# Rescheduling the second network's score dot products and its final ELU addition across the Vector engine's steps of a phase-0 window

A Trainium2 kernel in raw Bass, reviewed for correctness before it was run.

## The reference

~~~python
import numpy as np
import jax
import jax.numpy as jnp
def _softmax(x, axis=-1):
    return jax.nn.softmax(x, axis=axis)
def _gelu(x):
    return jax.nn.gelu(x, approximate=True)
def _silu(x):
    return jax.nn.silu(x)
def _sigmoid(x):
    return jax.nn.sigmoid(x)
def _layernorm(x, axis=-1, eps=1e-05):
    m = jnp.mean(x, axis=axis, keepdims=True)
    v = jnp.var(x, axis=axis, keepdims=True)
    return (x - m) / jnp.sqrt(v + eps)
def _scatter_add(tgt, idx, src, axis=0):
    return tgt.at[idx].add(src)
def _segment_sum(src, seg, n):
    return jax.ops.segment_sum(src, seg, n)
kernel_name = 'mk_adj_preln_d2_adj_r2_7c07cb'
def setup_inputs(seed: int=0):
    np.random.seed(seed)
    _w = jnp.asarray
    def _rec_inputs():
        import jax
        import jax.numpy as jnp
        _gk = jax.random.key(seed)
        x = -0.0002928 + 1 * jax.random.normal(jax.random.fold_in(_gk, 1), (128, 128, 256), jnp.float32)
        _a = jax.random.bernoulli(jax.random.fold_in(_gk, 2), 0.0625, (128, 128, 128))
        adj = _a.astype(jnp.int32)
        return (x, adj)
    x, adj = _rec_inputs()
    def _L0_gnn_setup():
        import jax, jax.numpy as jnp
        import numpy as np
        L = 3
        D = 256
        B, N = (8, 512)
        EPS = 1e-05
        def layernorm(x, gamma, beta):
            mu = jnp.mean(x, axis=-1, keepdims=True)
            var = jnp.var(x, axis=-1, keepdims=True)
            return (x - mu) * jax.lax.rsqrt(var + EPS) * gamma + beta
        key = jax.random.key(seed)
        ks = jax.random.split(key, 12)
        s = 1.0 / np.sqrt(D)
        node_features = jax.random.normal(ks[0], (B, N, D), dtype=jnp.float32)
        adjacency_matrix = jax.random.randint(ks[1], (B, N, N), 0, 2, dtype=jnp.int32)
        return {'node_features': node_features, 'adjacency_matrix': adjacency_matrix, 'attn_w': jax.random.normal(ks[2], (L, 2 * D), dtype=jnp.float32) * (1.0 / np.sqrt(2 * D)), 'attn_b': jax.random.normal(ks[3], (L,), dtype=jnp.float32) * 0.01, 'W1': jax.random.normal(ks[4], (L, D, 4 * D), dtype=jnp.float32) * s, 'b1': jnp.zeros((L, 4 * D), dtype=jnp.float32), 'W2': jax.random.normal(ks[5], (L, 4 * D, D), dtype=jnp.float32) * (1.0 / np.sqrt(4 * D)), 'b2': jnp.zeros((L, D), dtype=jnp.float32), 'g1': jnp.ones((L, D), dtype=jnp.float32), 'beta1': jnp.zeros((L, D), dtype=jnp.float32), 'g2': jnp.ones((L, D), dtype=jnp.float32), 'beta2': jnp.zeros((L, D), dtype=jnp.float32)}
    _L0_gnn_all = _L0_gnn_setup()
    _L0_gnn_in = {k: v for k, v in _L0_gnn_all.items() if k in ('attn_w', 'attn_b', 'W1', 'b1', 'W2', 'b2', 'g1', 'beta1', 'g2', 'beta2')}
    del _L0_gnn_all
    def _L1_gnn_setup():
        import jax, jax.numpy as jnp
        import numpy as np
        ALPHA = 0.2
        NEG_INF = -1000000000.0
        key = jax.random.key(seed)
        k1, k2, k3, k4, k5 = jax.random.split(key, 5)
        B, N, F_IN, F_OUT = (16, 512, 256, 256)
        graph_input = jax.random.normal(k1, (B, N, F_IN), dtype=jnp.float32)
        adj = jax.random.randint(k2, (B, N, N), 0, 2, dtype=jnp.int32)
        W = jax.random.normal(k3, (F_OUT, F_IN), dtype=jnp.float32) * (1.414 / np.sqrt(F_IN))
        a1 = jax.random.normal(k4, (F_OUT, 1), dtype=jnp.float32) * 0.1
        a2 = jax.random.normal(k5, (F_OUT, 1), dtype=jnp.float32) * 0.1
        return {'graph_input': graph_input, 'adj': adj, 'W': W, 'a1': a1, 'a2': a2}
    _L1_gnn_all = _L1_gnn_setup()
    _L1_gnn_in = {k: v for k, v in _L1_gnn_all.items() if k in ('W', 'a1', 'a2')}
    del _L1_gnn_all
    return {'x': x, 'adj': adj, 'L0_gnn_attn_w': _L0_gnn_in['attn_w'], 'L0_gnn_attn_b': _L0_gnn_in['attn_b'], 'L0_gnn_W1': _L0_gnn_in['W1'], 'L0_gnn_b1': _L0_gnn_in['b1'], 'L0_gnn_W2': _L0_gnn_in['W2'], 'L0_gnn_b2': _L0_gnn_in['b2'], 'L0_gnn_g1': _L0_gnn_in['g1'], 'L0_gnn_beta1': _L0_gnn_in['beta1'], 'L0_gnn_g2': _L0_gnn_in['g2'], 'L0_gnn_beta2': _L0_gnn_in['beta2'], 'L1_gnn_W': _L1_gnn_in['W'], 'L1_gnn_a1': _L1_gnn_in['a1'], 'L1_gnn_a2': _L1_gnn_in['a2']}
def reference(x, adj, L0_gnn_attn_w, L0_gnn_attn_b, L0_gnn_W1, L0_gnn_b1, L0_gnn_W2, L0_gnn_b2, L0_gnn_g1, L0_gnn_beta1, L0_gnn_g2, L0_gnn_beta2, L1_gnn_W, L1_gnn_a1, L1_gnn_a2):
    import jax
    import jax.numpy as jnp
    def _L0_gnn_ref(node_features, adjacency_matrix, attn_w, attn_b, W1, b1, W2, b2, g1, beta1, g2, beta2):
        import jax, jax.numpy as jnp
        import numpy as np
        L = 3
        D = 256
        B, N = (8, 512)
        EPS = 1e-05
        def layernorm(x, gamma, beta):
            mu = jnp.mean(x, axis=-1, keepdims=True)
            var = jnp.var(x, axis=-1, keepdims=True)
            return (x - mu) * jax.lax.rsqrt(var + EPS) * gamma + beta
        n = adjacency_matrix.shape[-1]
        mask = adjacency_matrix.astype(jnp.float32) + jnp.eye(n, dtype=jnp.float32) > 0
        x = node_features
        d = x.shape[-1]
        for l in range(attn_w.shape[0]):
            si = x @ attn_w[l, :d]
            sj = x @ attn_w[l, d:]
            scores = si[:, :, None] + sj[:, None, :] + attn_b[l]
            scores = jnp.where(scores >= 0, scores, 0.2 * scores)
            scores = jnp.where(mask, scores, -jnp.inf)
            attn = jax.nn.softmax(scores, axis=-1)
            agg = jnp.einsum('bij,bjd->bid', attn, x)
            h = layernorm(x + agg, g1[l], beta1[l])
            ff = jax.nn.gelu(h @ W1[l] + b1[l], approximate=False) @ W2[l] + b2[l]
            x = layernorm(h + ff, g2[l], beta2[l])
        return x
    def _L1_gnn_ref(graph_input, adj, W, a1, a2):
        import jax, jax.numpy as jnp
        import numpy as np
        ALPHA = 0.2
        NEG_INF = -1000000000.0
        h = jnp.einsum('bnf,of->bno', graph_input, W)
        f1 = h @ a1
        f2 = h @ a2
        e = f1 + jnp.swapaxes(f2, 1, 2)
        e = jax.nn.leaky_relu(e, negative_slope=ALPHA)
        scores = jnp.where(adj == 0, NEG_INF, e)
        attn = jax.nn.softmax(scores, axis=2)
        h_prime = jnp.einsum('bnm,bmf->bnf', attn, graph_input)
        return jax.nn.elu(h_prime)
    h = jnp.maximum(_layernorm(x, axis=-1), 0.0)
    x = x + _L0_gnn_ref(h, adj, L0_gnn_attn_w, L0_gnn_attn_b, L0_gnn_W1, L0_gnn_b1, L0_gnn_W2, L0_gnn_b2, L0_gnn_g1, L0_gnn_beta1, L0_gnn_g2, L0_gnn_beta2)
    h = jnp.maximum(_layernorm(x, axis=-1), 0.0)
    x = x + _L1_gnn_ref(h, adj, L1_gnn_W, L1_gnn_a1, L1_gnn_a2)
    return x
_drawn_inputs = setup_inputs
def setup_inputs(seed=0):
    import zlib
    import numpy as np
    out = dict(_drawn_inputs(seed))
    spreads = {'L0_gnn_b1': (0.0, 0.1),
     'L0_gnn_b2': (0.0, 0.1),
     'L0_gnn_g1': (1.0, 0.2),
     'L0_gnn_beta1': (0.0, 0.1),
     'L0_gnn_g2': (1.0, 0.2),
     'L0_gnn_beta2': (0.0, 0.1)}
    factors = {'L0_gnn_attn_b': 64.0}
    for name, (base, spread) in spreads.items():
        noise = np.random.default_rng([zlib.crc32(name.encode()), seed]).standard_normal(out[name].shape)
        drawn = base * np.exp(spread * noise) if base else spread * noise
        out[name] = jnp.asarray(drawn.astype(out[name].dtype))
    for name, factor in factors.items():
        out[name] = (out[name] * factor).astype(out[name].dtype)
    return out
~~~

## The kernel before

This version passed the check below.

Parts that the change does not touch are left out, as marked.

~~~python
from contextlib import ExitStack
import concourse.bass as bass
from concourse import mybir
ALU = mybir.AluOpType
ACT = mybir.ActivationFunctionType
AX_X = mybir.AxisListType.X
F32 = mybir.dt.float32
F16 = mybir.dt.float16
BF16 = mybir.dt.bfloat16
I32 = mybir.dt.int32
P = 128
EPS = 1e-5
SLOPE = 0.2
BIG = float(2.0 ** 100)
WSCALE = 64.0
LEAST = -3.0e38
GB = 4
SLOTS = 4
FIRST = -3
def graph_networks_kernel(nc, x, adj, attn_w, attn_b, W1, b1, W2, b2, g1, beta1, g2, beta2,
                          L1_W, L1_a1, L1_a2, out):
    B, NODES, D = x.shape
    L = attn_w.shape[0]
    F = W1.shape[2]
    assert NODES == P and D == 2 * P and F % P == 0 and B % (GB * SLOTS) == 0
    KD = D // P
    MF = F // P
    T = GB * P
    PER = L * SLOTS
    ITERS = B // (GB * SLOTS)
    STAGES = ITERS * PER
    GROUPS = ITERS * SLOTS
    LAG1 = PER - 2
    assert L == 3 and ITERS >= 3
    LAST = 3 * GROUPS + LAG1
# ... lines 36 to 39 left out
    def has(it, k):
        return not isinstance(it, int) or 0 <= it * PER + k < STAGES
    def has_group(it, s):
        return not isinstance(it, int) or 0 <= it * SLOTS + s < GROUPS
    def layer(k):
        return (k % PER) // SLOTS
# ... lines 46 to 57 left out
    with ExitStack() as ctx:
        def sb(name, shape, dt=F32):
            return ctx.enter_context(nc.sbuf_tensor(name, [P] + shape, dt))
        def bank(name):
            return ctx.enter_context(nc.psum_tensor(name, [P, T], F32))
        def sem(name):
            return ctx.enter_context(nc.semaphore(name))
# ... lines 65 to 81 left out
        l1a = sb("l1a", [KD, 2])
        uu = sb("uu", [2, D])
        ident = sb("ident", [P])
        mhalf = sb("mhalf", [GB])
# ... lines 86 to 121 left out
        ln3 = sb("ln3", [4, GB])
        hl = sb("hl", [GB, D])
        lscol = sb("lscol", [2 * GB])
        lv = sb("lv", [GB, P])
        le1 = sb("le1", [GB, P])
# ... lines 127 to 156 left out
        mask0_ok = sem("mask0_ok")
        score_cols = sem("score_cols")
        sj_ps = sem("sj_ps")
        masked = sem("masked")
# ... lines 161 to 185 left out
        l_small = sem("l_small")
        l_relu = sem("l_relu")
        mask1_ok = sem("mask1_ok")
        l_cols = sem("l_cols")
        l_sj = sem("l_sj")
        l_masked = sem("l_masked")
# ... lines 192 to 205 left out
        CONSTS = 10 * L + 3
# ... lines 207 to 212 left out
        def _(sp):
# ... lines 214 to 219 left out
            def load_nodes(it, s):
                if not isinstance(it, int) or it * SLOTS + s >= 1:
                    sp.wait_ge(relu_ok, group(it, s, 1, 0))
                apart(sp)
                sp.dma_start(xin[:], grp(x_dram, it, s)).then_inc(x_in, 16)
            def load_edges(it, s):
                if not isinstance(it, int) or it * SLOTS + s >= 1:
                    sp.wait_ge(mask0_ok, group(it, s - 1, 3, 1))
                apart(sp)
# ... lines 229 to 249 left out
            def window(it, k):
                if isinstance(it, int) and it == 0 and FIRST <= k < FIRST + L - 1:
                    piece(2 * (k - FIRST) + 2)
                    piece(2 * (k - FIRST) + 3)
                if has(it, k + 4) and layer(k + 4) == 0:
                    load_nodes(it, (k + 4) // PER * SLOTS + (k + 4) % PER)
                if has(it, k) and layer(k) == 2:
                    s = k % SLOTS
                    if not isinstance(it, int) or it >= 1:
                        sp.wait_ge(l_out, group(it, s - SLOTS, 2, 2))
                    apart(sp)
                    sp.dma_start(x1[s][:], grp(x_dram, it, s)).then_inc(res_in[s], 16)
                q, phase = l1_of(k + 2)
                if phase == 0 and has_group(it, q):
                    if not isinstance(it, int) or it * SLOTS + q >= 1:
                        sp.wait_ge(mask1_ok, group(it, q, 1, 0))
                    apart(sp)
                    sp.dma_start(adj1[:], grp(adj_dram, it, q)).then_inc(adj1_in, 16)
                q, phase = l1_of(k)
                if phase == 0 and has_group(it, q - 1):
                    sp.wait_ge(l_out, group(it, q - 1, 2, 2))
                    apart(sp)
# ... lines 272 to 278 left out
        def _(pe):
# ... lines 280 to 313 left out
            def ffn1(it, k, m):
                l, h = layer(k), k % 2
                if m == 0:
                    pe.wait_ge(h_lo, stage(it, k, 2, 2))
                    if isinstance(it, int) and it == 0 and k % SLOTS == 0:
                        pe.wait_ge(w_ok, 2 * l + 2)
                if m >= 2 or has(it, k - 1):
# ... lines 321 to 344 left out
            def window(it, k):
                q, phase = l1_of(k)
                l1 = has_group(it, q)
                if isinstance(it, int) and it == 0 and FIRST < k < FIRST + L:
                    hidden_bias(k - FIRST)
                for step in range(MF):
                    if has(it, k):
                        ffn1(it, k, step)
                    if step == 0 and l1 and phase == 1:
                        if has(it, k):
                            pe.wait_ge(h_lo, stage(it, k, 2, 1))
                        pe.wait_ge(l_cols, group(it, q, 2, 1))
                        score_rows(lscol, l_sj)
                    if step == 1 and has(it, k + 1):
                        pe.wait_ge(probs, stage(it, k + 1, 1, 1))
                        turn_probs(e1, pt_ps)
                    if step == 2 and has(it, k + 1):
                        pe.wait_ge(pt_ok, stage(it, k + 1, 1, 1))
                        if phase == 0 and has_group(it, q - 1):
                            pe.wait_ge(l_hp, group(it, q - 1, 2, 2))
                        aggregate(pts, xs[(k + 1) % SLOTS], agg_ps)
                    if step == 3 and has(it, k + 2):
                        if l1 and phase == 1:
                            pe.wait_ge(l_masked, group(it, q, 1, 1))
                        elif has(it, k):
                            pe.wait_ge(h_lo, stage(it, k, 2, 1))
                        pe.wait_ge(score_cols, stage(it, k + 2, 2, 1))
                        score_rows(scol[(k + 2) % SLOTS], sj_ps)
                    if step == 3 and l1 and phase == 2:
                        pe.wait_ge(l_probs, group(it, q, 1, 1))
                        turn_probs(le1, l_pt)
                    if step == 5 and l1 and phase == 2:
                        if has(it, k + 1):
                            pe.wait_ge(y_ok, stage(it, k + 1, 4, 2))
                        pe.wait_ge(l_pt_ok, group(it, q, 1, 1))
                        aggregate(lpts, hl, l_agg)
                    if step == 6 and has(it, k + 1):
                        pe.wait_ge(n_ok, stage(it, k + 1, 1, 1))
                        if has(it, k + 2):
                            pe.wait_ge(masked, stage(it, k + 2, 1, 1))
                        elif l1 and phase == 1:
                            pe.wait_ge(l_masked, group(it, q, 1, 1))
                        if l1 and phase == 2:
                            pe.wait_ge(l_pt_ok, group(it, q, 1, 1))
                        for c, ps in enumerate((psT0, psT1)):
# ... lines 390 to 398 left out
        def _(act):
# ... lines 400 to 411 left out
                for b in range(GB):
                    last = act.activation(dst[:, b, :], src[:, b, :], func,
                                          bias=ln[:, 3, b:b + 1], scale=ln[:, 1, b:b + 1])
                return last
            def two_exps(v, s, ea_, eb_):
                for b in range(GB):
                    act.activation(ea_[:, b, :], v[:, b, :], ACT.Exp, bias=s[:, 4, b:b + 1])
                for b in range(GB):
                    last = act.activation(eb_[:, b, :], v[:, b, :], ACT.Exp, bias=s[:, 6, b:b + 1], scale=SLOPE)
                return last
            def gelu(it, k, m):
                act.wait_ge(ffn1_ps, stage(it, k, MF, m + 1))
                if has(it, k - 1) or m >= 3:
                    act.wait_ge(g_ok, stage(it, k, MF, m - 2))
                n = (k * MF + m) % 3
                act.activation(gf[n][:], psH[m % 2][:], ACT.Gelu, bias=b1col[:, layer(k), m:m + 1],
                               scale=1.0 / WSCALE).then_inc(gelu_ok, 1)
            act.wait_ge(made, 3)
            act.wait_ge(b1_ps, 1)
            scale_piece(0)
            scale_piece(1)
            def window(it, k):
                q, phase = l1_of(k)
                l1 = has_group(it, q)
                if isinstance(it, int) and it == 0 and FIRST < k < FIRST + L:
                    scale_piece(2 * (k - FIRST))
                    scale_piece(2 * (k - FIRST) + 1)
                if isinstance(it, int) and it == 0 and k == 0:
                    act.wait_ge(b1_ok, L)
                for step in range(MF):
                    if step == 7 and has(it, k + 2):
                        act.wait_ge(soft_small, stage(it, k + 2, 8, 8))
                        two_exps(vv, sm, e1, e2).then_inc(exps, 1)
                    if has(it, k):
                        gelu(it, k, step)
                    if step == 7 and l1 and phase == 2:
                        act.wait_ge(l_min, group(it, q, 1, 1))
                        act.activation(ea[:], ea[:], ACT.Exp).then_inc(l_ea, 1)
                    if step == 1 and has(it, k + 1):
                        act.wait_ge(pt_ps, stage(it, k + 1, 1, 1))
                        act.activation(flat(pts[:]), psT1[:], ACT.Copy).then_inc(pt_ok, 1)
                    if step == 2 and l1 and phase == 0:
                        act.wait_ge(l_small, group(it, q, 4, 4))
                        norm(hl, x1[q % SLOTS], ln3, ACT.Relu).then_inc(l_relu, 1)
                    if step == 2 and has(it, k + 3) and layer(k + 3) == 0:
                        g = (k + 3) // PER * SLOTS + (k + 3) % PER
                        act.wait_ge(p_small, group(it, g, 4, 4))
                        norm(xs[g % SLOTS], xin, ln0, ACT.Relu).then_inc(relu_ok, 1)
                    if step == 3 and l1 and phase == 2:
                        act.wait_ge(l_pt, group(it, q, 1, 1))
                        act.activation(flat(lpts[:]), psT1[:], ACT.Copy).then_inc(l_pt_ok, 1)
                    if step == 3 and has(it, k - 1):
                        act.wait_ge(ln2_small, stage(it, k - 1, 4, 4))
                        norm(rr, rr, ln2, ACT.Identity).then_inc(n2_ok, 1)
                    if step == 2 and l1 and phase == 1:
                        act.wait_ge(l_soft, group(it, q, 7, 7))
                        two_exps(lv, lsm, le1, le2).then_inc(l_exps, 1)
                    if step == 5 and has(it, k + 1):
                        act.wait_ge(ln1_small, stage(it, k + 1, 4, 4))
                        norm(yb, yb, ln1, ACT.Identity).then_inc(n_ok, 1)
                    if step == 6 and has(it, k + 1):
                        for c, ps in enumerate((psT0, psT1)):
                            act.wait_ge(nt_ps, stage(it, k + 1, 2, c + 1))
                            act.activation(hth[(k + 1) % 2][:, c, :], ps[:], ACT.Copy).then_inc(h_hi, 1)
            walk(act, window)
        @block.vector
        def _(dve):
            def split_piece(n):
                l = n // 2
                hi, lo = ((w1h, w1l), (w2h, w2l))[n % 2]
                hi, lo = (t[:, l].rearrange("p a b -> p (a b)") for t in (hi, lo))
                dve.wait_ge(scaled, n + 1)
                dve.tensor_copy(hi, stage_w[n % 2]).then_inc(w_hi, 1)
                dve.wait_ge(w_hi, n + 1)
                dve.tensor_tensor(lo, stage_w[n % 2], hi, ALU.subtract).then_inc(w_ok, 1)
            def hidden_bias(l):
                dve.wait_ge(b1_ps, l + 1)
                dve.tensor_tensor(b1col[:, l, :], psH[0][:, 0:MF], b1raw[:, l, :], ALU.add).then_inc(b1_ok, 1)
            def stats(src, st, lo, hi):
                for b in range(lo, hi):
                    last = dve.bn_stats(st[:, b, :], src[:, b, :])
                return last
            def mean_var(st, mv):
                apart(dve)
                for b in range(GB):
                    last = dve.bn_aggr(mv[:, b, :], st[:, b, :])
                return last
            def dot_scores(src, ws, h, cols):
                for b in range(GB):
                    last = dve.tensor_tensor_reduce(junk[:, h * GB + b, :], src[:, b, :], ws[h], 1.0, 0.0,
                                                    ALU.mult, ALU.add, cols[:, h * GB + b:h * GB + b + 1])
                return last
            def mask_rows(mask, v, s):
                apart(dve)
                for b in range(GB):
                    last = dve.tensor_tensor_reduce(v[:, b, :], psT0[:, b * P:(b + 1) * P], mask[:, b, :], 1.0,
                                                    LEAST, ALU.add, ALU.max, s[:, 0, b:b + 1])
                return last
            def gelu_parts(it, k, m):
                n = (k * MF + m) % 3
                dve.wait_ge(gelu_ok, stage(it, k, MF, m + 1))
                dve.tensor_copy(ghi[:, m, :], gf[n][:]).then_inc(g_hi, 1)
                dve.wait_ge(g_hi, stage(it, k, MF, m + 1))
                dve.tensor_tensor(glo[:, m, :], gf[n][:], ghi[:, m, :], ALU.subtract).then_inc(g_ok, 1)
            def residual(it, k):
                dve.wait_ge(rb_ok, stage(it, k, 2, 2))
                if has(it, k - 1):
                    dve.wait_ge(x_ok, stage(it, k - 1, 2, 2))
                    if layer(k - 1) == 2:
                        dve.wait_ge(x1_ok, group(it, (k - 1) // PER * SLOTS + (k - 1) % SLOTS, 1, 1))
                for pr in range(2):
                    dve.wait_ge(ffn2_ps, stage(it, k, 2, pr + 1))
                    dst = flat(rr[:, 2 * pr:2 * pr + 2, :])
                    dve.scalar_tensor_tensor(out=dst, in0=psY[pr][:], scalar=1.0 / WSCALE,
                                             in1=flat(rb[k % 2][:, 2 * pr:2 * pr + 2, :]),
                                             op0=ALU.mult, op1=ALU.add).then_inc(r_ok, 1)
            def residual_stats(it, k):
                for pr in range(2):
                    dve.wait_ge(r_ok, stage(it, k, 2, pr + 1))
                    last = stats(rr, st2, 2 * pr, 2 * pr + 2)
                last.then_inc(ln2_stats, 1)
                dve.wait_ge(ln2_stats, stage(it, k, 2, 1))
                mean_var(st2, mv2).then_inc(ln2_stats, 1)
            def probabilities(ea_, eb_, sums):
                for b in range(GB):
                    last = dve.scalar_tensor_tensor(out=ea_[:, b, :], in0=ea_[:, b, :], scalar=1.0,
                                                    in1=eb_[:, b, :], op0=ALU.mult, op1=ALU.max,
                                                    accum_out=sums[:, b:b + 1])
                return last
            dve.wait_ge(consts_in, 16 * CONSTS)
            hidden_bias(0)
            dve.wait_ge(uu_ps, 1)
            dve.tensor_copy(uu[:].rearrange("p a d -> p (a d)"), psH[1][:]).then_inc(uu_ok, 1)
            split_piece(0)
            split_piece(1)
            def window(it, k):
                q, phase = l1_of(k)
                l1 = has_group(it, q)
                if isinstance(it, int) and it == 0 and FIRST < k < FIRST + L:
                    hidden_bias(k - FIRST)
                    split_piece(2 * (k - FIRST))
                    split_piece(2 * (k - FIRST) + 1)
                for step in range(MF):
                    if step == 0 and l1 and phase == 2:
                        dve.wait_ge(l_exps, group(it, q, 1, 1))
                        probabilities(le1, le2, lrsum).then_inc(l_probs, 1)
                    if step == 0 and has(it, k + 3) and layer(k + 3) == 0:
                        g = (k + 3) // PER * SLOTS + (k + 3) % PER
                        dve.wait_ge(x_in, group(it, g, 16, 16))
                        stats(xin, st0, 0, GB).then_inc(p_stats, 1)
                        dve.wait_ge(p_stats, group(it, g, 2, 1))
                        mean_var(st0, mv0).then_inc(p_stats, 1)
                    if step == 1 and l1 and phase == 0:
                        dve.wait_ge(x1_ok, group(it, q, 1, 1))
                        stats(x1[q % SLOTS], st3, 0, GB).then_inc(l_stats, 1)
                        dve.wait_ge(l_stats, group(it, q, 2, 1))
                        mean_var(st3, mv3).then_inc(l_stats, 1)
                    if step == 1 and l1 and phase == 1:
                        dve.wait_ge(l_sj, group(it, q, 1, 1))
                        dve.wait_ge(mask1_ok, group(it, q, 1, 1))
                        mask_rows(mask1, lv, lsm).then_inc(l_masked, 1)
                    if step == 2 and has(it, k - 1):
                        residual_stats(it, k - 1)
                    if step in (2, 4) and has(it, k + 2):
                        n, h = k + 2, int(step == 4)
                        if h == 0:
                            if layer(n) == 0:
                                dve.wait_ge(relu_ok, group(it, n // PER * SLOTS + n % PER, 1, 1))
                            else:
                                dve.wait_ge(x_ok, stage(it, n - 4, 2, 2))
                            if has(it, n - 1):
                                dve.wait_ge(score_cols, stage(it, n - 1, 2, 2))
                            if has_group(it, q - (phase == 0)):
                                dve.wait_ge(l_cols, group(it, q - (phase == 0), 2, 2))
                        dot_scores(xs[n % SLOTS], (rows[:, layer(n), 5, :], rows[:, layer(n), 4, :]), h,
                                   scol[n % SLOTS]).then_inc(score_cols, 1)
                    if step == 3 and has(it, k + 1):
                        s = (k + 1) % SLOTS
                        dve.wait_ge(probs, stage(it, k + 1, 1, 1))
                        dve.reciprocal(rinv[:], rsum[:]).then_inc(y_ok, 1)
                        dve.wait_ge(y_ok, stage(it, k + 1, 4, 1))
                        if has(it, k):
                            dve.wait_ge(rb_ok, stage(it, k, 2, 1))
                        for b in range(GB):
                            if b % 2 == 0:
                                dve.wait_ge(agg_ps, stage(it, k + 1, 2, 1 + b // 2))
                            last = dve.scalar_tensor_tensor(
                                out=yb[:, b, :], in0=psG[b // 2][:, b % 2 * D:(b % 2 + 1) * D],
                                scalar=rinv[:, b:b + 1], in1=xs[s][:, b, :], op0=ALU.mult, op1=ALU.add)
                        last.then_inc(y_ok, 1)
                        dve.wait_ge(y_ok, stage(it, k + 1, 4, 2))
                        stats(yb, st1, 0, GB).then_inc(y_ok, 1)
                        dve.wait_ge(y_ok, stage(it, k + 1, 4, 3))
                        mean_var(st1, mv1).then_inc(y_ok, 1)
                    if step == 4 and has(it, k + 2):
                        dve.wait_ge(sj_ps, stage(it, k + 2, 1, 1))
                        if layer(k + 2) == 0:
                            g = (k + 2) // PER * SLOTS + (k + 2) % PER
                            dve.wait_ge(mask0_ok, group(it, g, 3, 3))
                        mask_rows(mask0[(k + 2) % SLOTS], vv, sm).then_inc(masked, 1)
                    if step == 4 and l1 and phase == 0:
                        if has(it, k + 2):
                            dve.wait_ge(score_cols, stage(it, k + 2, 2, 2))
                        elif has_group(it, q - 1):
                            dve.wait_ge(l_cols, group(it, q - 1, 2, 2))
                        dve.wait_ge(l_relu, group(it, q, 1, 1))
                        for h in range(2):
                            dot_scores(hl, (uu[:, 1, :], uu[:, 0, :]), h, lscol).then_inc(l_cols, 1)
                    if step == 5 and l1 and phase == 2:
                        dve.wait_ge(l_probs, group(it, q, 1, 1))
                        dve.reciprocal(lrinv[:], lrsum[:]).then_inc(l_recip, 1)
                        dve.wait_ge(l_recip, group(it, q, 1, 1))
                        for b in range(GB):
                            if b % 2 == 0:
                                dve.wait_ge(l_agg, group(it, q, 2, 1 + b // 2))
                            last = dve.tensor_scalar(hp[:, b, :], psG[b // 2][:, b % 2 * D:(b % 2 + 1) * D],
                                                     lrinv[:, b:b + 1], None, ALU.mult)
                            if b % 2:
                                last.then_inc(l_hp, 1)
                        dve.wait_ge(l_hp, group(it, q, 2, 2))
                        if not isinstance(it, int) or it * SLOTS + q >= 2:
                            dve.wait_ge(out_st[q % 2], it * (16 * SLOTS // 2) + 16 * (q // 2))
                        dve.scalar_tensor_tensor(out=flat(ob[q % 2][:]), in0=flat(hp[:]), scalar=0.0,
                                                 in1=flat(x1[q % SLOTS][:]), op0=ALU.max, op1=ALU.add).then_inc(l_out, 1)
                    if step == 5 and phase == 0 and has_group(it, q - 1):
                        dve.wait_ge(l_out, group(it, q - 1, 2, 1))
                        dve.wait_ge(l_ea, group(it, q - 1, 1, 1))
                        o = flat(ob[(q - 1) % 2][:])
                        dve.scalar_tensor_tensor(out=o, in0=flat(ea[:]), scalar=-1.0,
                                                 in1=o, op0=ALU.add, op1=ALU.add).then_inc(l_out, 1)
                    if step == 7 and has(it, k + 1):
                        for c, ps in enumerate((psT0, psT1)):
                            dve.wait_ge(h_hi, stage(it, k + 1, 2, c + 1))
                            dve.tensor_tensor(htl[(k + 1) % 2][:, c, :], ps[:], hth[(k + 1) % 2][:, c, :],
                                              ALU.subtract).then_inc(h_lo, 1)
                    if step == 7 and has(it, k + 2):
                        dve.wait_ge(exps, stage(it, k + 2, 1, 1))
                        probabilities(e1, e2, rsum).then_inc(probs, 1)
                    if step == 1 and has(it, k - 1):
                        residual(it, k - 1)
                    if has(it, k):
                        gelu_parts(it, k, step)
            walk(dve, window)
        @block.gpsimd
        def _(pool):
            pool.memset(ident[:], 0.0).then_inc(zeroed, 1)
            pool.wait_ge(zeroed, 1)
            pool.affine_select(out=ident[:], in_=ident[:], compare_op=ALU.not_equal, fill=1.0, base=0,
                               pattern=[[-1, P]], channel_multiplier=1).then_inc(made, 1)
            pool.memset(mhalf[:], -0.5).then_inc(made, 1)
            pool.wait_ge(consts_in, 16 * CONSTS)
            apart(pool)
            pool.tensor_scalar(g1s[:], g1col[:], WSCALE, None, ALU.mult).then_inc(made, 1)
            pool.tensor_tensor(rows[:, :, 1, :], rows[:, :, 1, :], b2row, ALU.add).then_inc(made, 1)
            pool.wait_ge(made, 4)
            def inverse_std(mv, ln, s, at):
                apart(pool)
                pool.tensor_scalar(ln[:, 0, :], mv[:, :, 1], EPS, None, ALU.add).then_inc(s, 1)
                pool.wait_ge(s, at(1))
                pool.tensor_tensor(ln[:, 1, :], ln[:, 0, :], mhalf[:], ALU.pow).then_inc(s, 1)
                pool.wait_ge(s, at(2))
                pool.tensor_tensor(ln[:, 2, :], mv[:, :, 0], ln[:, 1, :], ALU.mult).then_inc(s, 1)
                pool.wait_ge(s, at(3))
                apart(pool)
                pool.tensor_scalar(ln[:, 3, :], ln[:, 2, :], -1.0, None, ALU.mult).then_inc(s, 1)
            def shifts(t, c, s, at):
                pool.tensor_tensor(t[:, 1, :], t[:, 0, :], c, ALU.add).then_inc(s, 1)
                pool.wait_ge(s, at(1))
                apart(pool)
                pool.tensor_scalar(t[:, 2, :], t[:, 1, :], SLOPE, None, ALU.mult).then_inc(s, 1)
                pool.tensor_scalar(t[:, 1, :], t[:, 1, :], 0.0, 1.0 - SLOPE, ALU.max, ALU.mult).then_inc(s, 1)
                pool.tensor_scalar(t[:, 5, :], c, SLOPE, None, ALU.mult).then_inc(s, 1)
                pool.wait_ge(s, at(4))
                pool.tensor_tensor(t[:, 3, :], t[:, 1, :], t[:, 2, :], ALU.add).then_inc(s, 1)
                pool.wait_ge(s, at(5))
                pool.tensor_tensor(t[:, 4, :], c, t[:, 3, :], ALU.subtract).then_inc(s, 1)
                pool.tensor_tensor(t[:, 6, :], t[:, 5, :], t[:, 3, :], ALU.subtract).then_inc(s, 1)
            def window(it, k):
                q, phase = l1_of(k)
                l1 = has_group(it, q)
                if has(it, k + 3) and layer(k + 3) == 0:
                    g = (k + 3) // PER * SLOTS + (k + 3) % PER
                    pool.wait_ge(p_stats, group(it, g, 2, 2))
                    if not isinstance(it, int) or it * SLOTS + g >= 1:
                        pool.wait_ge(relu_ok, group(it, g, 1, 0))
                    inverse_std(mv0, ln0, p_small, lambda j: group(it, g, 4, j))
                if l1 and phase == 0:
                    pool.wait_ge(l_stats, group(it, q, 2, 2))
                    inverse_std(mv3, ln3, l_small, lambda j: group(it, q, 4, j))
                if l1 and phase == 1:
                    pool.wait_ge(l_masked, group(it, q, 1, 1))
                    shifts(lsm, lscol[:, GB:2 * GB], l_soft, lambda j: group(it, q, 7, j))
                if has(it, k - 1):
                    pool.wait_ge(ln2_stats, stage(it, k - 1, 2, 2))
                    inverse_std(mv2, ln2, ln2_small, lambda j: stage(it, k - 1, 4, j))
                if has(it, k + 2) and layer(k + 2) == 0:
                    g = (k + 2) // PER * SLOTS + (k + 2) % PER
                    pool.wait_ge(mask0_ok, group(it, g, 3, 2))
                    apart(pool)
                    pool.tensor_scalar(mask0[g % SLOTS][:], adjt[:], 0.0, -BIG, ALU.is_le, ALU.mult).then_inc(mask0_ok, 1)
                if l1 and phase == 0:
                    pool.wait_ge(adj1_in, group(it, q, 16, 16))
                    apart(pool)
                    pool.tensor_scalar(mask1[:], adj1[:], 0.0, -BIG, ALU.is_equal, ALU.mult).then_inc(mask1_ok, 1)
                if has(it, k + 1):
                    pool.wait_ge(y_ok, stage(it, k + 1, 4, 4))
                    inverse_std(mv1, ln1, ln1_small, lambda j: stage(it, k + 1, 4, j))
                if has(it, k + 2):
                    s = (k + 2) % SLOTS
                    pool.wait_ge(score_cols, stage(it, k + 2, 2, 2))
                    pool.wait_ge(masked, stage(it, k + 2, 1, 1))
                    apart(pool)
                    pool.tensor_scalar(sm[:, 7, :], scol[s][:, GB:2 * GB], abias[:, layer(k + 2), 0:1], None,
                                       ALU.add).then_inc(soft_small, 1)
                    pool.wait_ge(soft_small, stage(it, k + 2, 8, 1))
                    shifts(sm, sm[:, 7, :], soft_small, lambda j: stage(it, k + 2, 8, 1 + j))
                if has(it, k - 1):
                    l, s = layer(k - 1), (k - 1) % SLOTS
                    last_layer = l == L - 1
                    pool.wait_ge(n2_ok, stage(it, k - 1, 1, 1))
                    pool.tensor_tensor(rr[:], rr[:], rows[:, l, 2:3, :].broadcast_to((P, GB, D)),
                                       ALU.mult).then_inc(x_ok, 1)
                    pool.wait_ge(x_ok, stage(it, k - 1, 2, 1))
                    dst = rr if last_layer else xs[s]
                    pool.tensor_tensor(dst[:], rr[:], rows[:, l, 3:4, :].broadcast_to((P, GB, D)),
                                       ALU.add).then_inc(x_ok, 1)
                    if last_layer:
                        g = (k - 1) // PER * SLOTS + s
                        pool.wait_ge(x_ok, stage(it, k - 1, 2, 2))
                        pool.wait_ge(res_in[s], (it + (k - 1) // PER) * 16 + 16)
                        pool.tensor_tensor(x1[s][:], x1[s][:], rr[:], ALU.add).then_inc(x1_ok, 1)
                if l1 and phase == 2:
                    pool.wait_ge(l_hp, group(it, q, 2, 2))
                    apart(pool)
                    pool.tensor_scalar(ea[:], hp[:], 0.0, None, ALU.min).then_inc(l_min, 1)
                if has(it, k + 1):
                    l, h = layer(k + 1), (k + 1) % 2
                    pool.wait_ge(n_ok, stage(it, k + 1, 1, 1))
                    pool.tensor_tensor(rb[h][:], yb[:], rows[:, l, 0:1, :].broadcast_to((P, GB, D)),
                                       ALU.mult).then_inc(rb_ok, 1)
                    pool.wait_ge(rb_ok, stage(it, k + 1, 2, 1))
                    pool.tensor_tensor(rb[h][:], rb[h][:], rows[:, l, 1:2, :].broadcast_to((P, GB, D)),
                                       ALU.add).then_inc(rb_ok, 1)
                if has(it, k + 3) and layer(k + 3) == 0:
                    g = (k + 3) // PER * SLOTS + (k + 3) % PER
                    pool.wait_ge(adj_in, group(it, g, 16, 16))
                    apart(pool)
                    pool.tensor_copy(adjt[:], adjin[:]).then_inc(mask0_ok, 1)
                    pool.wait_ge(mask0_ok, group(it, g, 3, 1))
                    pool.tensor_tensor(adjt[:], adjt[:], ident[:].rearrange("p (a j) -> p a j", a=1)
                                       .broadcast_to((P, GB, P)), ALU.add).then_inc(mask0_ok, 1)
            walk(pool, window)
_INS = ['x', 'adj', 'L0_gnn_attn_w', 'L0_gnn_attn_b', 'L0_gnn_W1', 'L0_gnn_b1', 'L0_gnn_W2', 'L0_gnn_b2',
        'L0_gnn_g1', 'L0_gnn_beta1', 'L0_gnn_g2', 'L0_gnn_beta2', 'L1_gnn_W', 'L1_gnn_a1', 'L1_gnn_a2']
_OUTS = [((128, 128, 256), 'float32')]
def kernel(**inputs):
    import numpy as _np
    import concourse.bacc as _bacc
    from concourse import mybir as _mybir
    from concourse.bass_utils import run_bass_kernel_spmd as _run
    nc = _bacc.Bacc("TRN2", target_bir_lowering=False, num_devices=1)
    arrays, args = {}, []
    for name in _INS:
        a = _np.ascontiguousarray(inputs[name])
        arrays[f"in_{name}_dram"] = a
        args.append(nc.dram_tensor(f"in_{name}_dram", a.shape, _mybir.dt.from_np(a.dtype), kind="ExternalInput").ap())
    for i, (shape, dtype) in enumerate(_OUTS):
        dt = _mybir.dt.from_np(_np.dtype(dtype))
        args.append(nc.dram_tensor(f"out_{i}_dram", shape, dt, kind="ExternalOutput").ap())
    graph_networks_kernel(nc, *args)
    r = _run(nc, [arrays], core_ids=[0])
    got = tuple(r.results[0][f"out_{i}_dram"] for i in range(len(_OUTS)))
    return got[0]
~~~

## The change

In a phase-0 window the Vector engine did both halves of the second network's score dot products in step 4, just before the GELU split that the feed-forward pipeline waits for. The change does one half in step 4 and the other in step 5, so that the GELU work of step 4 starts sooner. The previous group's closing `exp(min(h, 0)) - 1` addition moves from step 5 to step 3, which makes room in step 5 and lets the output store start earlier. The arithmetic and the number of semaphore increments stay the same.

~~~diff
--- before.py
+++ after.py
@@ -608,16 +608,17 @@
                         if layer(k + 2) == 0:
                             g = (k + 2) // PER * SLOTS + (k + 2) % PER
                             dve.wait_ge(mask0_ok, group(it, g, 3, 3))
                         mask_rows(mask0[(k + 2) % SLOTS], vv, sm).then_inc(masked, 1)
-                    if step == 4 and l1 and phase == 0:
-                        if has(it, k + 2):
-                            dve.wait_ge(score_cols, stage(it, k + 2, 2, 2))
-                        elif has_group(it, q - 1):
-                            dve.wait_ge(l_cols, group(it, q - 1, 2, 2))
-                        dve.wait_ge(l_relu, group(it, q, 1, 1))
-                        for h in range(2):
-                            dot_scores(hl, (uu[:, 1, :], uu[:, 0, :]), h, lscol).then_inc(l_cols, 1)
+                    if step in (4, 5) and l1 and phase == 0:
+                        h = int(step == 5)
+                        if h == 0:
+                            if has(it, k + 2):
+                                dve.wait_ge(score_cols, stage(it, k + 2, 2, 2))
+                            elif has_group(it, q - 1):
+                                dve.wait_ge(l_cols, group(it, q - 1, 2, 2))
+                            dve.wait_ge(l_relu, group(it, q, 1, 1))
+                        dot_scores(hl, (uu[:, 1, :], uu[:, 0, :]), h, lscol).then_inc(l_cols, 1)
                     if step == 5 and l1 and phase == 2:
                         dve.wait_ge(l_probs, group(it, q, 1, 1))
                         dve.reciprocal(lrinv[:], lrsum[:]).then_inc(l_recip, 1)
                         dve.wait_ge(l_recip, group(it, q, 1, 1))
@@ -632,9 +633,9 @@
                         if not isinstance(it, int) or it * SLOTS + q >= 2:
                             dve.wait_ge(out_st[q % 2], it * (16 * SLOTS // 2) + 16 * (q // 2))
                         dve.scalar_tensor_tensor(out=flat(ob[q % 2][:]), in0=flat(hp[:]), scalar=0.0,
                                                  in1=flat(x1[q % SLOTS][:]), op0=ALU.max, op1=ALU.add).then_inc(l_out, 1)
-                    if step == 5 and phase == 0 and has_group(it, q - 1):
+                    if step == 3 and phase == 0 and has_group(it, q - 1):
                         dve.wait_ge(l_out, group(it, q - 1, 2, 1))
                         dve.wait_ge(l_ea, group(it, q - 1, 1, 1))
                         o = flat(ob[(q - 1) % 2][:])
                         dve.scalar_tensor_tensor(out=o, in0=flat(ea[:]), scalar=-1.0,
~~~

## The check

The check is the build for the chip, then a run in the instruction-level simulator with its race detector on. The run must end, and the outputs must be finite and agree with the reference within bounds. The ways it can end:

A. it passes
B. a data race: two accesses to the same memory (SBUF, PSUM or DRAM) that nothing orders, a PSUM bank conflict among them
C. a semaphore race: a wait that different increments can meet, or an increment or clear that is not ordered with a wait and can change what the wait sees
D. deadlock or hang: instructions wait on each other for ever, whether the build finds the cycle, the simulator stops, or the run times out
E. NaN or inf turns up in an output or on the way
F. wrong values: finite, but they differ from the reference by more than the check allows
G. a read of memory that was never written or still holds another tile's data, or an access out of bounds
H. the build refuses the kernel: no space, an operand or instruction that the hardware rules do not allow, or a check of the builder such as low-precision accumulation
I. the chip stops the program with an error

## The review, before the run

The definition of `l1_of` is not shown. `LAG1 = PER - 2 = 10` and `LAST = 3 * GROUPS + LAG1` suggest that group g runs phases 0, 1 and 2 in windows 10+3g, 11+3g and 12+3g. With B=128 there are 8 iterations, 96 stages and 32 groups.

**Earlier wait on `l_ea` (deadlock).** This is the largest new risk. In window w, step 3, the Vector engine waits for `l_ea` of group q-1. ScalarE raises it at the end of step 7 of window w-1, after `l_min`.
- Pool raises `l_min` in window w-1 after `l_hp` of q-1, which the Vector engine finished in step 5 of that window.
- Pool's earlier waits there (`masked`, `n2_ok`, `res_in`) need nothing from Vector window w.
- In the steady state the y block just above already waits for `agg_ps`. That needs ScalarE's `pt_ok` from step 1 of window w, which follows `l_ea` in ScalarE's order.
- In the tail that block is absent, but the chain still lies wholly in window w-1. No cycle.

**`l_out`.** The Vector engine is the only incrementer, with two per group: step 5 of phase 2, then the moved addition. `dve.wait_ge(l_out, group(it, q - 1, 2, 1))` still precedes the in-place update of `ob`. SP's store and its `x1` reload wait for value (2, 2).
- An earlier (2, 2) releases only `ob` and `x1[s]`. The last reader of `x1[s]` is the (2, 1) instruction, and ScalarE's read was ordered by `l_relu` two windows before that.
- The last window (106: phase 0, q=32) still runs the addition, because the block tests only `has_group(it, q - 1)`.

**`ea` and `hp`.** Pool overwrites `ea` for group q after `l_hp` of q, two windows after the moved read. `hp` is rewritten in the same later window, after the Vector engine has seen `l_ea` of q-1. Both gaps widen.

**`junk`.** Both halves write disjoint rows `h * GB + b`.
- The wait on `score_cols` (2, 2) at h=0 covers rows 4–7 as well, since the h=1 call comes later on the same engine.
- Between steps 4 and 5 only `gelu_parts` runs, and it does not use `junk`.
- The next user is step 2 of the following window, where phase 1 gives `q - (phase == 0) = q`. It waits for `l_cols` (2, 2), which is now raised in step 5 and so still earlier.
- The tail branch waits for `l_cols` of q-1, as before.

**`lscol`.** This place deserves the least trust, because the second half is now written later.
- PE waits only for `l_cols` (2, 1) in step 0 of phase 1. The body of `score_rows` is not shown. The main path calls it after `score_cols` (2, 1) while half 1 may still be in progress, and Pool takes `GB:2 * GB` as the other half, so PE must read columns 0–3.
- In the steady state PE also waits for `h_lo`, which comes from step 7, after step 5. In the tail only the half-0 wait remains; the old code had the same overlap there.
- Pool reads columns 4–7 after `l_masked`. The Vector engine raises that in window w+1, behind the half-1 dots in its FIFO. The old code relied on the same order.
- For write after read, `l_relu` of q follows Pool's window-w `l_small`, which is after the shifts of q-1. PE's earlier read is closed by `l_sj`.

**`hl`.** Its next write is ScalarE's norm for group q+1, three windows later behind `l_stats` and `l_small`. The step-5 read is well before that.

**Counts.** `l_cols` gains 1 in step 4 and 1 in step 5, still 2 per group, from one engine. `h = int(step == 5)` gives 0 and then 1, with the operand order unchanged (`uu[:, 1, :]`, then `uu[:, 0, :]`). The inner `h` collides with no later use in the step.

**PSUM.** The moved instructions touch only SBUF. In the tail, `psT0` reuse by PE still follows half 0, which is behind the last `psT0` reads in Vector order.

**Build and numerics.** The instructions, shapes and dtypes are the ones that built before. There is no new rounding, and nothing unwritten is read.

Chances: A 94%, B 2%, C 0.5%, D 2%, E 0.2%, F 0.6%, G 0.2%, H 0.3%, I 0.2%.

Forecast: A

## The result

The version passed the check.

## Which parts matter

Each of these was run through the same check:

- the change without its part at lines 612 to 619 (from `if step == 4 and l1 and phase == 0:`) of the kernel before: passed the check
- the change without its part at lines 636 to 636 (from `if step == 5 and phase == 0 and has_group(it, q - 1):`) of the kernel before: passed the check

## Why

`l1_of` is not printed. From `LAG1 = PER - 2` and `LAST = 3 * GROUPS + LAG1`, the likely reading is that group q has phases 0, 1 and 2 in windows 10+3q, 11+3q and 12+3q. Let w be a phase-0 window; it closes group q-1 and opens group q.

**The earlier wait for `l_ea`.** On the Vector engine the waiter now stands in step 3 of w. The holder is ScalarE's `act.activation(ea[:], ea[:], ACT.Exp).then_inc(l_ea, 1)`, at the end of step 7 of w-1. That needs Pool's `l_min`, which needs `l_hp`, which the Vector engine raised in step 5 of w-1. Nothing printed on this chain needs the Vector engine's step 3 of w.

While `has(it, k + 1)` holds, the y block that runs before it in step 3 already waits for `agg_ps`. PE raises that only after `pt_ok` from ScalarE's step 1 of w, which follows `l_ea` in ScalarE's order. In the tail that block is absent and `dve.wait_ge(l_ea, group(it, q - 1, 1, 1))` carries the order alone. A move that lost this line would leave the tail's read of `ea` unordered with the Exp (not run).

**`ob` updated in place.** The add reads and writes `ob[(q - 1) % 2]`, which the phase-2 instruction wrote. `dve.wait_ge(l_out, group(it, q - 1, 2, 1))` moved with it. Both increments of a group come from the Vector engine, in the same order as before, so SP's wait for the second still means a finished result.

**`lscol` in two steps.** PE waits for only the first increment: `pe.wait_ge(l_cols, group(it, q, 2, 1))`. Where no other wait gives the order, that is right only if the first call writes the half PE reads. `h = int(step == 5)` gives 0 in step 4, and Pool takes `lscol[:, GB:2 * GB]`, so PE's half is inferred to be columns 0–3.

Writing `int(step == 4)` would have made the first increment announce columns 4–7, and the wait would no longer have covered columns 0–3 (not run). Where `has(it, k)` is false, `h_lo` adds no order. Taking B = 128, these phase-1 windows are 98, 101 and 104. In the windows before them no `gelu_parts` runs, so half 1 follows half 0 almost as in the old code.

Pool's read of columns 4–7 has no `l_cols` wait. It rests on `l_masked`, which the Vector engine raises in w+1 after both halves.

**`junk` and `hl`.** While `has(it, k + 2)` holds, the wait at h = 0 for `score_cols` (2, 2) covers all eight rows of `junk`, so step 5 needs no new wait; the tail branch also stands at h = 0, unchanged. The wait for `l_relu` also stands at h = 0, earlier on the same engine. The next user of `junk` waits for `l_cols` (2, 2). Dropping the `l_relu` wait along with the loop would have let the dots read `hl` during the ScalarE norm in the tail, where no `gelu_parts` of step 3 gives that order through `gelu_ok` (not run).

**What the runs decide.** The full change passed. So did the version with the dots left in step 4, and the version with the add left in step 5. Each part therefore passes the check by itself, and neither repairs the other.

**What they do not settle.** No time was shown, so any gain is open. The bodies of `l1_of`, `score_rows` and part of PE's window are not printed. The no-cycle argument is therefore a reading of the visible lines, which the passing runs agree with.

## On a chip

Pool's read of `lscol[:, GB:2 * GB]` has no wait on `l_cols` and relies on the Vector engine finishing its instructions in order. The Trainium skill's page "TensorE: Matmul & The Clock Gate" calls that queue strict FIFO, but no chip run is shown. The moved add has two SBUF inputs, and the skill's page "SBUF — State Buffer" says such an instruction contends with GpSimd instructions that read SBUF, so its cost in step 3 also stays open.

## The review in hindsight

The forecast was right. The step that decided it was tracing the earlier `l_ea` wait back through `l_min` and `l_hp` to window w-1. The review also noted that "the y block just above already waits for `agg_ps`", so in the steady state the moved wait adds no new dependency. It then treated the tail separately, where that block is missing.

On `lscol` the review picked the right doubtful place. It compared the split with the old code's own overlap in the tail, and did not rest on the `h_lo` wait alone. That PE reads columns 0–3 was inferred from the main path and from Pool's slice, since the body of `score_rows` is left out; the review said so, and the passing runs agree with it. No real flaw stands out.

## What to carry to other kernels

When work moves to an earlier step of a software pipeline, follow each wait it carries back to the raising instruction, and check that nothing on that path needs anything the waiting engine does after the wait. Repeat this for the tail, where the neighbouring blocks that supplied order may be absent. When a loop is split over two steps, check which half the first increment now announces and who waits for only that one. Also check that the waits at the first half cover the buffers of the second.
